# A change to a kernel

A Trainium2 kernel in raw Bass. Each change is traced through the code before it is run; then its result is given, and at the end why.

## The inputs

From the reference program:

~~~python
kernel_name = 'mk_gnn_resnorm_d4_gnn_r16_839b92'
~~~

The reference program's inputs, by name, type and shape:

~~~text
x: float32 [6250, 256]
src: int32 [106250]
dst: int32 [106250]
edge_weight: float32 [106250]
L0_gnn_w_self: float32 [256, 256]
L0_gnn_w_neigh: float32 [256, 256]
L1_gnn_W1: float32 [3, 256, 256]
L1_gnn_b1: float32 [3, 256]
L1_gnn_W2: float32 [3, 256, 256]
L1_gnn_b2: float32 [3, 256]
L1_gnn_eps: float32 [3]
L1_gnn_gamma: float32 [3, 256]
L1_gnn_beta: float32 [3, 256]
L2_gnn_W_gc: float32 [256, 256]
L2_gnn_b_gc: float32 [256]
L2_gnn_W_res: float32 [256, 256]
L2_gnn_b_res: float32 [256]
L2_gnn_Wg: float32 [256, 64]
L2_gnn_bg: float32 [64]
L2_gnn_w1: float32 [64, 256, 512]
L2_gnn_b1: float32 [64, 512]
L2_gnn_w2: float32 [64, 512, 256]
L2_gnn_b2: float32 [64, 256]
L2_gnn_gamma: float32 [256]
L2_gnn_beta: float32 [256]
L3_gnn_weight: float32 [256, 256]
L3_gnn_learnable_diag: float32 [256]
L3_gnn_bias: float32 [256]
~~~

## The kernel

This version passes the check below. Parts that the changes do not touch are left out, as marked.

~~~python
import itertools
import concourse.bass as bass
from concourse import mybir
from contextlib import ExitStack
N = 6250
E = 106250
D = 256
P = 128
NT = -(-N // P)
LAST = N - (NT - 1) * P
NPAD = NT * P
QT = 4
NQ = -(-NT // QT)
QW = QT * D
EP = 125
EC = E // EP
HALF = 6
ROUND = 2 * HALF
ER = -(-EC // (2 * ROUND)) * 2
NCH = (-(-((E + (P - 1) * NT) // P) // HALF) | 1) * HALF
NH = NCH // HALF
NR = (NH + 1) // 2
EW = NCH
# ... lines 24 to 37 left out
def general(nc, ctx, a, out, PS):
    f32, i32, u32, bf16 = mybir.dt.float32, mybir.dt.int32, mybir.dt.uint32, mybir.dt.bfloat16
# ... lines 40 to 44 left out
    def sem(name):
        s = ctx.enter_context(nc.semaphore(f"general_{name}"))
        numbers.append(s.num)
        return s
# ... lines 49 to 55 left out
    X = sb("X", NT * D)
    Hb = sb("Hb", NT * D)
    ACC = sb("ACC", NT * D)
    ring = sb("ring", 4 * QW)
    pick = sb("pick", 2 * QW)
    REC = sb("REC", NCH * 4)
# ... lines 62 to 92 left out
    def bank(b, w=512, off=0):
        return PS[:, b * 512 + off:b * 512 + off + w]
    Z = ring[:, 0:2 * QW]
# ... lines 96 to 127 left out
    s_hist = [sem(f"histogram_halves{n}_done") for n in range(4)]
# ... lines 129 to 147 left out
    s_fin = sem("outputs_final")
# ... lines 149 to 171 left out
    s_cu = sem("combined")
# ... lines 173 to 176 left out
    s_bns = sem("batch_root_made")
# ... lines 178 to 190 left out
    OHL = [hcols(n)[:, 0:HALF * P // 2].bitcast(bf16).rearrange("p (c m) -> p c m", c=HALF) for n in (0, 2, 12, 13)]
    OHH = [hcols(n)[:, 512:512 + (HALF * NT + 1) // 2].bitcast(bf16)[:, 0:HALF * NT].rearrange("p (c m) -> p c m", c=HALF)
# ... lines 193 to 215 left out
        def link(self, ins):
            ins.then_inc(self.s, 1)
            self.at = self.at + 1
            self.n += 1
            wait(self.e, self.s, self.at) if self.alone else self.e.wait_ge(self.s, self.at)
            self.alone = False
# ... lines 222 to 234 left out
    def groups(e, steps=None, per=0):
        last = NT - (NQ - 1) * QT
        yield 0, QT, QT
        if steps is None:
            with e.Fori(1, NQ - 2) as q:
                yield q, QT, QT
        else:
            yield from ((q, QT, QT) for q in steps.loop(1, NQ - 2, per))
        yield NQ - 2, QT, last
        yield NQ - 1, last, 0
# ... lines 245 to 260 left out
    def part(buf, q, nt):
        return at(buf, q * QW, nt * D)
    def tiles(v, nt):
        return v.rearrange("p (t d) -> p t d", t=nt)
    def vec(n, nt):
        return VEC[:, n * D:(n + 1) * D].unsqueeze(1).broadcast_to((P, nt, D))
# ... lines 267 to 302 left out
        mm = nc.tensor.matmul
# ... lines 304 to 355 left out
        for q, nt, nxt in groups(pe):
# ... lines 357 to 382 left out
        for q, nt, _ in groups(act):
# ... lines 384 to 389 left out
        for q, nt, _ in groups(act):
# ... lines 391 to 472 left out
        for q, nt, _ in groups(dve):
# ... lines 474 to 482 left out
        for q, nt, _ in groups(dve, V, 6):
# ... lines 484 to 693 left out
    def general_pe(pe):
        mm = nc.tensor.matmul
# ... lines 696 to 716 left out
        def hist_half(b, i, h, first):
            pe.wait_ge(s_oh[2 * b + h], i)
            for j in range(HALF):
                last = mm(bank(6 + b, NT), OHL[2 * b + h][:, j, :], OHH[2 * b + h][:, j, :], start=first and j == 0, stop=False,
                          skip_group_check=True)
# ... lines 722 to 817 left out
    def general_act(act):
        S = Steps(act, s_act)
# ... lines 820 to 854 left out
        def normalise(key, q, nt, dst, second=0):
# ... lines 856 to 931 left out
    def general_dve(dve):
        V = Steps(dve, s_dve)
# ... lines 934 to 1002 left out
        A = Steps(dve, s_sorta)
# ... lines 1004 to 1018 left out
        def one_hot(b, i, h, n):
            hi, lo = ((HI, LO), (SHI, SLO))[b]
            c = (i - 1) * ROUND + h * HALF
            if n == 0:
                if not (fixed(i) and i == 1):
                    dve.wait_ge(s_hist[2 * b + h], i - 1)
                l3 = at(lo, c, HALF).unsqueeze(2).broadcast_to((P, HALF, P))
                v.tensor_tensor(OHL[2 * b + h], iota[:, :].unsqueeze(1).broadcast_to((P, HALF, P)), l3, ALU.is_equal)
            else:
                h3 = at(hi, c, HALF).unsqueeze(2).broadcast_to((P, HALF, NT))
                v.tensor_tensor(OHH[2 * b + h], iota[:, 0:NT].unsqueeze(1).broadcast_to((P, HALF, NT)), h3,
                                ALU.is_equal).then_inc(s_oh[2 * b + h], 1)
# ... lines 1031 to 1041 left out
        def add_half(k, i, h, more=True):
# ... lines 1043 to 1046 left out
            for j, t in enumerate(at_tile):
# ... lines 1048 to 1051 left out
                slot = h * HALF + j
                v.tensor_tensor(ACC[:, DS(t, D)], ACC[:, DS(t, D)], PS[:, slot * D:(slot + 1) * D], ALU.add).then_inc(s_acc, 1)
# ... lines 1054 to 1067 left out
        def statistics(key, q, nt, second=0):
# ... lines 1069 to 1081 left out
        def consume(k, q, nt):
            dve.wait_ge(s_mm, q + NQ * k + 1)
            if k == 4:
                dve.wait_ge(s_gate, q + 1)
                v.tensor_copy(part(ACC, q, nt), U[:, 0:nt * D]).then_inc(s_u, 1)
# ... lines 1087 to 1089 left out
            if not (fixed(q) and q == 0):
                dve.wait_ge(s_fin, q + NQ * k)
# ... lines 1092 to 1105 left out
            if k in (1, 2, 3):
# ... lines 1107 to 1110 left out
                if k < 3:
                    v.tensor_scalar(part(Hb, q, nt), U[:, 0:nt * D], 0.0, None, ALU.max).then_inc(s_fin, 1)
# ... lines 1113 to 1116 left out
        for k in range(PASSES):
# ... lines 1118 to 1120 left out
            if k:
                dve.wait_ge(s_fin, NQ * k)
# ... lines 1123 to 1140 left out
            if k == 0:
                dve.wait_ge(s_hist[0], NR - 1)
                chunk_tiles(V, 1)
            if k == 1:
                for n in range(1, 4):
                    dve.wait_ge(s_hist[n], NR - 1)
# ... lines 1147 to 1167 left out
WT = 18
# ... lines 1169 to 1172 left out
ENDB = -(-ROWS // P)
GC = 3
GT = WT // GC
SLOTS = 9
MORE = 3
RING = (SLOTS + MORE) // GC
RS = D + 4
CW = 3 * WT
STORED = 24
# ... lines 1182 to 1188 stand in the diff
DSTEPS = GT * (len(SPARSE[1]) - 2)
APART = 9
SORTED1 = 13
SHORT = {0: 0, 1: 2, 2: 4, 3: 5, 4: 6, 5: 7, 6: 9, 8: 10, 9: 11}
BINNED = [(0, t) for t in DENSE] + [(1 if j < SORTED1 else 3, t) for j, t in enumerate(SPARSE[1])]
BIN_AT = [APART * i for i in range(ND)] + [3 + 11 * (i % SORTED1) for i in range(NT - ND)]
BUILT = [(0, t) for t in DENSE] + [(5, t) for t in WEIGHTED[5]]
PACE = GT * (NT - len(WEIGHTED[5])) // len(WEIGHTED[5]) - 1
BUILD_AT = [APART * i for i in range(ND)] + [PACE * i for i in range(len(WEIGHTED[5]))]
SUMMED = [(k, t) for k in (0, 5) for t in WEIGHTED[k]]
NB = 13
OXN = 12
OWN = 3
QN = 7
QA = 4
QB = [NT * n // QN for n in range(QN + 1)]
HEAD = QB[QA]
HEAD_PACE = (4, 1, 1, 1, 1, 6, 7, 7)
TAIL = len(HEAD_PACE)
# ... lines 1208 to 1214 stand in the diff
RP = 2 * D
HST = RP + 2
PL = NT * HST
# ... lines 1218 to 1221 left out
BIN = 64
BC = 26
STOREB = 21
MCR = 120
# ... lines 1226 to 1235 stand in the diff
def widened_at(k, e):
    i, x = divmod(e, XN)
    b = i * NT + XB[x]
# ... lines 1239 to 1241 left out
def freed_at(k, q):
    i, n = divmod(q, QN)
    return widened_at(k, i * XN + max(x for x in range(XN) if XB[x] < QB[n + 1]))
# ... lines 1245 to 1276 left out
for _k in range(1, 5):
    _at = 0
    for _r in range(RBG):
        _stored = max(SEQ[_k - 1][PLACE[_k - 1][t]][0] for t in range(3 * _r, min(3 * _r + 3, NT))) + OFFSETS[_k - 1]["S"]
        _at = max(_at + 1, _stored + 2, (GROUPS[0] - 6 if _k == 1 else DSTEPS + 1) + _r)
        REBUILD[_k][_at] = _r
FIN_BN = 4 * NT
FIN_5 = FIN_BN + NQ
LN_BN = 5 * NT
LN_5 = LN_BN + NQ
FIRST_ROWS = 30
HCH = 18
# ... lines 1289 to 1295 stand in the diff
for _k in DENSE_PASSES:
    for _e in range(ND * XN):
        WIDEN.setdefault(widened_at(_k, _e), []).append((_k, _e))
    for _q in range(QA, ND * QN):
        REFILL.setdefault(freed_at(_k, _q - QA), []).append((_k, _q))
def gnn(nc, a, out):
    f32, i32, u32, bf16 = mybir.dt.float32, mybir.dt.int32, mybir.dt.uint32, mybir.dt.bfloat16
# ... lines 1303 to 1306 left out
    with ctx:
        PS = ctx.enter_context(nc.psum_tensor("PS", [P, 8 * 512], f32))
# ... lines 1309 to 1316 left out
        def sem(name):
            return fast.enter_context(nc.semaphore(name))
# ... lines 1319 to 1331 left out
        HH = sb("HH", 3 * NT * D)
        ACC, Hb, X = (HH[:, n * NT * D:(n + 1) * NT * D] for n in range(3))
# ... lines 1334 to 1336 left out
        def rounded(name, at, cols):
            return nc.alloc_sbuf_tensor_at(name, [P, cols], f32r, offset=base + 4 * at)
        WIDE_AT = -(-PL // 8) * 8
        BB = -(-(WIDE_AT + XA * XW) // 8) * 8
# ... lines 1341 to 1344 left out
        REC = sb("REC", NCH * 4)
# ... lines 1346 to 1359 left out
        LANES1 = sb("LANES1", P, bf16)[:, :]
# ... lines 1361 to 1407 left out
        s_un = sem("bins_unpacked")
# ... lines 1409 to 1413 left out
        s_slot = [pool_sem(f"slot{j}_gathered") for j in range(SLOTS + MORE)]
# ... lines 1415 to 1421 left out
        s_bw = sem("weighted_banks_done")
# ... lines 1423 to 1451 left out
        s_fin = sem("outputs_final")
        s_tab = sem("tables_stored")
        s_oh = sem("source_one_hots_built")
        s_hist = sem("source_histograms_done")
# ... lines 1456 to 1485 left out
        s_cu = sem("combined")
        s_bnv = sem("batch_vectors_loaded")
        s_cen = sem("rows_centred")
# ... lines 1489 to 1494 stand in the diff
        def bank(b, w=512, off=0):
            return PS[:, b * 512 + off:b * 512 + off + w]
        R = REC[:, 0:NCH * 3].bitcast(i32).rearrange("p (t f j) -> p t f j", t=NT, f=3)
# ... lines 1498 to 1516 left out
        HB = BB + 2 * NT * BC + 8 * WT + 3 * WT + 5 * WT // 2 + 2 * NT * (WT + 1) + 2 * NT + WT * BC * 5 // 2 + 8 * BC
# ... lines 1518 to 1520 left out
        spot, limit = [0], [PL]
        def scratch(cols, dt=f32):
            v = HH[:, spot[0]:spot[0] + cols]
            spot[0] += cols
            assert spot[0] <= limit[0]
            return v.bitcast(dt) if dt != f32 else v
        iota1 = scratch(2 * P)
        iota1b = scratch(P, bf16)
        UP = scratch(2)
        WXS = [scratch(2 * P) for _ in range(OWN)]
        WXD = [scratch(4 * P) for _ in range(OWN)]
        AW32 = [scratch(4 * P) for _ in range(OWN)]
# ... lines 1533 to 1539 stand in the diff
        X0 = HH[:, spot[0]:spot[0] + NT * D]
        X0_AT = spot[0]
        assert X0_AT + NT * D <= PL
        spot[0], limit[0] = BB, HB
        B5ALL = scratch(2 * NT * BC)
        B5 = B5ALL.rearrange("p (f s c) -> p f s c", f=2, s=NT)
        BS = [scratch(WT), scratch(WT), bank(7, WT, 256)] + [scratch(WT) for _ in range(6)]
        BSI = [scratch(WT, i32) for _ in range(3)]
        LAM, COLB = bank(7, WT, 288), bank(7, WT, 320)
        FLDB = scratch(5 * WT // 2, bf16).rearrange("p (f k) -> p f k", f=5)
        FLDP = bank(7, 5 * WT, 352).rearrange("p (f k) -> p f k", f=5)
        NONE = bank(7, 1, 448)
        OHCU = scratch(2 * NT * (WT + 1))
        OHB = OHCU[:, 0:NT * (WT + 1)].rearrange("p (s k) -> p s k", s=NT)
# ... lines 1554 to 1566 stand in the diff
        ENDS = HH[:, S0 + NCH * 4:S0 + NCH * 4 + 8].bitcast(i32)
        ENDH = HH[:, S0 + NCH * 4 + 8:S0 + NCH * 4 + 16]
        GE = HH[:, S0 + NCH * 4 + 16:S0 + NCH * 4 + 16 + ENDB * NT].rearrange("p (b t) -> p b t", b=ENDB)
        PADW = 173
        PADT = [HH[:, S0 + NCH * 4 + 512 + n * PADW:S0 + NCH * 4 + 512 + (n + 1) * PADW].bitcast(i32) for n in range(2)]
        GROW = HH[:, S0 + NCH * 4 + 1024:S0 + NCH * 4 + 1024 + P].bitcast(i32)
        GLT = HH[:, S0 + NCH * 4 + 1024 + P:S0 + NCH * 4 + 1024 + 2 * P]
        RIDX = HH[:, S0 + NCH * 4 + 1536:S0 + NCH * 4 + 1537].bitcast(u32)
        LIM = HH[:, S0 + NCH * 4 + 1537:S0 + NCH * 4 + 1538]
# ... lines 1576 to 1588 left out
        BU = [ring[:, j * QW:(j + 1) * QW] for j in range(2)]
        BST, BMV, BSM = ([ring[:, 8 * D + j * 64 + lo:8 * D + j * 64 + lo + w] for j in range(2)] for lo, w in ((0, 24), (24, 8), (32, 16)))
        GW = NT * NE
        spot[0], limit[0] = BB, AB_AT - 5 * D
# ... lines 1593 to 1617 left out
        spot[0] = 0
# ... lines 1619 to 1625 left out
        PI = [packing(BC, i32) for _ in range(4)]
# ... lines 1627 to 1640 left out
            def link(self, ins):
                ins.then_inc(self.s, 1)
                self.at = self.at + 1
                self.n += 1
                wait(self.e, self.s, self.at) if self.alone else self.e.wait_ge(self.s, self.at)
                self.alone = False
# ... lines 1647 to 1653 left out
        def groups():
            return [(q, min(QT, NT - q * QT)) for q in range(NQ)]
# ... lines 1656 to 1668 left out
        def part(buf, q, nt):
            return at(buf, q * QW, nt * D)
        def tile(buf, q):
            return buf[:, q * D:(q + 1) * D]
        def tiles(v, nt):
            return v.rearrange("p (t d) -> p t d", t=nt)
        def vec(n, nt):
            return VEC[:, n * D:(n + 1) * D].unsqueeze(1).broadcast_to((P, nt, D))
# ... lines 1677 to 1761 left out
        def pair_at(u, pos):
            own = BUILT[u][1] // 4
            return ([m for m in range(NB - 1) if m != own] + [NB - 1, own])[pos]
# ... lines 1765 to 1770 left out
        def weighted_bank(u, pos):
            return 4 + (2 * ((NB * u + pos) % 2) if BUILT[u][0] == 5 else 0)
# ... lines 1773 to 1805 left out
        def _(sp):
# ... lines 1807 to 1812 left out
            whole = ENDB - 1
# ... lines 1814 to 1850 left out
            for d0 in range(0, NT, 7):
                starts = load_values(sp, STI, d0, 7, FLEN - CAPT)
                for d in range(d0, d0 + 7):
                    if d >= 4:
                        sp.wait_ge(s_r[d % 4], 16 * (d // 4))
                    sp.dma_start(R[:, d], frows[:, DS(starts[d - d0], CAPT)].rearrange("f (p j) -> p f j", p=P)).then_inc(s_r[d % 4], 16)
                if d0 == 0:
                    sp.dma_start(tiles(X0[:, 0:(NT - 1) * D], NT - 1),
                                 a["x"][0:(NT - 1) * P, :].rearrange("(t p) d -> p t d", p=P)).then_inc(s_x, 16)
                    sp.dma_start(X0[0:LAST, (NT - 1) * D:NT * D], a["x"][(NT - 1) * P:N, :]).then_inc(s_x, 16)
            def store_block(i):
                sp.wait_ge(s_be, NB * (i + 1))
                sp.dma_start(a_dram[i], AST[i % 2][:, 0:NT * P]).then_inc(s_as[i % 2], 16)
            def store_row(k, p):
# ... lines 1865 to 1872 left out
                sp.wait_ge(s_fin, fin_count(k, p) + 1)
                sp.dma_start(out[q * P:q * P + n, :], tile(Hb, q)[0:n, :]).then_inc(s_out, 16)
            def store_features(p):
                q = tile_at(3, p)
                sp.wait_ge(s_fin, fin_count(3, p) + 1)
# ... lines 1878 to 1897 left out
            def load_quarter(k, a):
# ... lines 1899 to 1903 left out
                sp.dma_start(AB[n % QA][:, 0:w], a_dram[i][:, QB[q] * P:QB[q + 1] * P]).then_inc(s_al[n % QA], 16)
            def load_rows(k, r):
                n = rebuilt(k, r)
                if r == 0 and k == 1:
                    for j in range(2):
                        sp.wait_ge(s_as[j], 16 * len(range(j, ND, 2)))
                    sp.wait_ge(s_wq, NB * len(WEIGHTED[0]))
                wait_planes(sp, rows_needed(k, r))
                if r == 0 and k > 1:
                    sp.wait_ge(s_dq, XN * ND * (k - 1))
# ... lines 1914 to 1922 left out
            for k in range(5):
# ... lines 1924 to 1931 left out
                if k == 3:
                    sp.wait_ge(s_hist, NHG)
                for g in range(STEPS[k]):
                    if k < 4 and g == (GROUPS[0] - 8 if k == 0 else DSTEPS):
                        if k == 0:
                            for j in range(2):
                                sp.wait_ge(s_as[j], 16 * len(range(j, ND, 2)))
# ... lines 1939 to 1972 left out
            for e in range(NE):
# ... lines 1974 to 1986 left out
                sp.dma_start(B2B[j], a["L2_gnn_b2"][e:e + 1, :].broadcast_to((P, D))).then_inc(s_wl[e % WBUF], 16)
# ... lines 1988 to 2009 left out
            for q, nt in groups():
                sp.wait_ge(s_fin, q + FIN_BN + 1)
                rows = tables[5][q * QT * P:(q * QT + nt) * P, :]
                sp.dma_start(rows.rearrange("(t p) d -> p t d", p=P), tiles(part(X, q, nt), nt)).then_inc(s_tab, 16)
            weights(5)
            for g in range(STEPS[5]):
                for u, n in build_step(5, g):
                    if n == 0:
                        v = u - ND
                        if v >= 2:
                            sp.wait_ge(s_un, v - 1)
# ... lines 2021 to 2035 left out
        def _(pool):
# ... lines 2037 to 2052 left out
            def gather(k, g):
# ... lines 2054 to 2059 left out
                for j in range(GC):
                    c = g % GT * GC + j
                    at_rows = IDX5[:, t * WT + c:t * WT + c + 1] if k == 5 else R[:, t, 1, c:c + 1].bitcast(u32)
                    slot = n % RING * GC + j
                    dense = k in DENSE_PASSES
                    to = slot_row(k, slot, 0, RP).bitcast(f32) if dense else slot_row(k, slot, 0, D)
                    pool.indirect_dma_start(to, None, planes[k] if dense else tables[k],
                                            bass.IndirectOffsetOnAxis(ap=at_rows, axis=0)).then_inc(s_slot[slot], 16)
# ... lines 2068 to 2087 left out
                pool.wait_ge(s_ys[j], 16 * (MCR // MB))
            for n in range(2 * NT):
                t, s = n // 2, n % 2
                if n >= 8:
# ... lines 2092 to 2097 stand in the diff
                gather(5, g)
            with pool.If(capacity_exceeded(pool) == 1):
                pool.wait_ge(s_out, 16 * NT)
                pool.drain().then_inc(s_here, 1)
# ... lines 2102 to 2106 left out
        def _(pe):
# ... lines 2108 to 2121 left out
            def products(k, g):
# ... lines 2123 to 2127 left out
                for i in range(GC):
                    slot = n % RING * GC + i
                    c = g % GT * GC + i
                    pe.wait_ge(s_slot[slot], slot_count(k, n, slot))
# ... lines 2132 to 2177 left out
            def blocks_of(u, pos, b, sources, targets, slot):
                m, t = pair_at(u, pos), BUILT[u][1]
                spare = (slot - 1) % len(sources)
                for j in range(1 if m == NB - 1 else 2):
                    w = P if m == NB - 1 else 2 * P
                    own = 2 * m + j == t // 2
                    last = mm(bank(b, w, j * 2 * P), sources[slot][:, j * P:(j + 1) * P], targets[slot][:, j * 2 * P:j * 2 * P + w],
                              start=True, stop=not own, skip_group_check=True)
                    for c, half in ((0, 1), (1, 0), (1, 1)) if own else ():
                        o = (2 * c + half) * P
# ... lines 2188 to 2193 stand in the diff
                pe.wait_ge(s_oxd, f + 1)
                if f >= 2:
                    pe.wait_ge(s_be, f - 1)
                blocks_of(u, pos, 5 + f % 2, OXS, OXD, f % OXN).then_inc(s_bb, 1)
            def weighted_blocks(u, pos):
                f = NB * weighted(u) + pos
                if BUILT[u][0] == 0:
                    pe.wait_ge(s_wp, f + 1)
                else:
                    pe.wait_ge(s_oxs, NB * u + pos + 1)
                    pe.wait_ge(s_oxd, NB * u + pos + 1)
# ... lines 2205 to 2211 stand in the diff
                if v == 0 and pos == 0:
                    pe.wait_ge(s_x, 32)
                if pos == 0 and SUMMED[v][0] == 0 and v:
# ... lines 2215 to 2218 left out
                sources = bins_of(pair_at(u, pos))
# ... lines 2220 to 2223 left out
            def block_build(u, n):
                if BUILT[u][0] == 0:
# ... lines 2226 to 2229 left out
                        weighted_blocks(u, pos)
                    for pos in weighted_places(u, n - 3):
                        weighted_products(u, pos)
# ... lines 2233 to 2239 stand in the diff
                n = nth(k, p)
                pe.wait_ge(s_z, n + 1)
                if k == 0 and p == 0:
# ... lines 2243 to 2350 left out
            for n in range(2 * NT):
# ... lines 2352 to 2354 left out
                mm(bank(1, P), OHHI[:, n * P:(n + 1) * P], c, start=n == 0, stop=n == 2 * NT - 1, skip_group_check=True).then_inc(s_inv, 1)
# ... lines 2356 to 2405 left out
            pe.wait_ge(s_cu, 2)
            mm(bank(3, D), ones[:, :], tile(ACC, 0), start=True, stop=True).then_inc(s_bnm, 1)
            for t in range(NT):
                pe.wait_ge(s_csq, t + 1)
                lanes = onesl[:, :] if t == NT - 1 else ones[:, :]
                mm(bank(0, D), lanes, CEN[t % 4], start=t == 0, stop=t == NT - 1, skip_group_check=True)
                mm(bank(1, D), lanes, CSQ[t % 4], start=t == 0, stop=t == NT - 1, skip_group_check=True).then_inc(s_bnm, 1)
            pe.wait_ge(s_xf, 64)
            for q, nt in groups():
# ... lines 2415 to 2420 left out
                if q == 0:
                    pe.wait_ge(s_bns, 3)
# ... lines 2423 to 2434 left out
        def _(act):
            S = Steps(act, s_act)
# ... lines 2437 to 2474 left out
            def normalise(k, p):
# ... lines 2476 to 2488 left out
                last.then_inc(s_fin, 1)
# ... lines 2490 to 2494 left out
            def block_copies(u, n):
# ... lines 2496 to 2503 left out
                for pos in weighted_places(u, n - 2) if weighted(u) is not None else ():
                    f = NB * weighted(u) + pos
                    w = len(bins_of(pair_at(u, pos))) * P
                    act.wait_ge(s_bw, f + 1)
                    if f >= OWN:
                        act.wait_ge(s_wq, f - OWN + 1)
                    fn(AW32[f % OWN][:, 0:w], bank(weighted_bank(u, pos), w), ACT.Copy).then_inc(s_bwe, 1)
            def keep_bins(b):
# ... lines 2512 to 2514 left out
                for half in range(2):
                    lanes = slice(half * BIN, (half + 1) * BIN)
# ... lines 2517 to 2521 left out
                fn(B5[:, :, t, BC - 1:BC], new[:, :, BC - 1:BC], ACT.Copy).then_inc(s_bin, 1)
            def source_one_hots(u, pos):
                f = NB * u + pos
                m = pair_at(u, pos)
                if BUILT[u][0] == 0:
# ... lines 2527 to 2530 left out
                    to, lanes = OXS[f % OXN], BINS[u % 2]
                else:
                    if pos == 0:
# ... lines 2534 to 2540 stand in the diff
                fn(to, to, ACT.Relu, bias=ones[:, 0:1], scale=-1.0).then_inc(s_oxs, 1)
            def weighted_one_hots(u, pos):
                fw = NB * weighted(u) + pos
                f = NB * u + pos
                act.wait_ge(s_oxs, f + 1)
                act.wait_ge(s_oxd, f + 1)
                if fw >= OWN:
                    act.wait_ge(s_bw, fw - OWN + 2)
                m = pair_at(u, pos)
# ... lines 2550 to 2571 left out
            def one_pass(k):
                for g in range(STEPS[k]):
# ... lines 2574 to 2581 left out
                    for of, e in WIDEN.get((k, g), []):
                        widen(of, e)
                    for u, n in build_step(k, g):
                        block_copies(u, n)
# ... lines 2586 to 2594 stand in the diff
                        if name in ("Q", "Q2"):
# ... lines 2596 to 2602 stand in the diff
                            keep_bins(b)
                    for u, n in build_step(k, g):
                        block_one_hots(u, n)
            for k in range(5):
# ... lines 2607 to 2620 left out
            def first_weights(c):
                wait(act, s_here_w, needs[c])
                fn(W1S[c % 2], HH[:, DS(slots[c] + W_AT, 2 * HID)], ACT.Copy).then_inc(s_w1, 1)
# ... lines 2624 to 2655 left out
            act.wait_ge(s_bns, 1)
            fn(row(2), row(2), ACT.Sqrt).then_inc(s_bns, 1)
            for q, nt in groups():
# ... lines 2659 to 2666 left out
                last.then_inc(s_fin, 1)
# ... lines 2668 to 2676 left out
        def _(dve):
# ... lines 2678 to 2687 left out
            v.tensor_tensor(GE, iota[:, 0:NT].unsqueeze(1).broadcast_to((P, ENDB, NT)),
                            ENDH[:, 0:ENDB].unsqueeze(2).broadcast_to((P, ENDB, NT)), ALU.is_gt).then_inc(s_setup, 1)
# ... lines 2690 to 2700 left out
            def picks(k, g):
# ... lines 2702 to 2708 left out
                for j in range(GC):
                    c = t * WT + g % GT * GC + j
                    slot = n % RING * GC + j
# ... lines 2712 to 2719 left out
            def sort_into_bins(b, n):
                of, t = BINNED[b]
                dl, own, s1, rank, over, base, most, valid, rest_ = BS
# ... lines 2723 to 2725 left out
                if n == 0:
# ... lines 2727 to 2751 left out
                    v.tensor_reduce(BCNT, ohs, AX.X, ALU.add).then_inc(s_bd, 1)
# ... lines 2753 to 2776 left out
                if n == 7:
# ... lines 2778 to 2780 left out
                    v.tensor_tensor(MVF, OHC.unsqueeze(2).broadcast_to((P, WT, 5, BC)),
                                    FLDP.rearrange("p f k -> p k f").unsqueeze(3).broadcast_to((P, WT, 5, BC)), ALU.mult).then_inc(s_bd, 1)
                if n == 10:
                    dve.wait_ge(s_bp, 2 * b + 2)
                    bins = BINS[b % 2]
                    if b >= 2:
                        dve.wait_ge(s_bin, b - 1)
                        dve.wait_ge(s_oxs, NB * min(b - 1, ND))
                        before = [u for u in range(min(b - 1, ND)) if weighted(u) is not None]
                        if before:
                            dve.wait_ge(s_wp, NB * len(before))
# ... lines 2792 to 2799 left out
                    v.tensor_tensor(bins[:, 2, :], bins[:, 2, :], moved(1), ALU.add).then_inc(s_bd, 1)
            def block_build(u, n):
                of, t = BUILT[u]
                v_ = weighted(u)
                if of == 5 and n == 2:
                    i = u - ND
                    dve.wait_ge(s_raw[i % 2], raw_count(i % 2, i))
                    if i >= 2:
                        dve.wait_ge(s_oxs, NB * (u - 1))
                    raw, bins = RAW5[i % 2], BINS5[i % 2]
                    whole, low, high = UNI
                    V.link(v.tensor_copy(whole, raw[:, 0:BC]))
# ... lines 2812 to 2820 stand in the diff
                    m = pair_at(u, pos)
                    if of == 0:
                        if pos == 0:
# ... lines 2824 to 2828 left out
                    else:
                        fw = NB * v_ + pos
                        dve.wait_ge(s_bw, fw - OWN + 2)
                    for j in range(2):
                        c = slice(2 * m + j, 2 * m + j + 1)
# ... lines 2834 to 2841 stand in the diff
                codes, weight = CRAW[:, 0, t, :], CRAW[:, 1, t, :]
                whole, low, lane, tile_of = PI
                if n == 0:
                    dve.wait_ge(s_b5l, 16)
                    V.link(v.tensor_copy(whole, codes))
                    v.tensor_scalar(low, whole, 255, None, ALU.bitwise_and)
                    v.tensor_scalar(lane, whole, 8, P - 1, ALU.arith_shift_right, ALU.bitwise_and)
                    v.tensor_scalar(tile_of, whole, 15, None, ALU.arith_shift_right)
# ... lines 2850 to 2871 left out
                if n == 2:
# ... lines 2873 to 2875 left out
                    v.tensor_tensor(CMV, COC.unsqueeze(2).broadcast_to((P, BC, 6, WT)),
                                    FLD.rearrange("p f k -> p k f").unsqueeze(3).broadcast_to((P, BC, 6, WT)), ALU.mult).then_inc(s_cp, 1)
# ... lines 2878 to 2887 left out
            def low_part(k, p):
                m = new_row(k, p)
                dve.wait_ge(s_fin, fin_count(k, p) + 1)
                wait_planes(dve, m, [m % HNB])
# ... lines 2892 to 2904 stand in the diff
                    sort_into_bins(b, n)
                for u, n in build_step(k, g):
                    block_build(u, n)
# ... lines 2908 to 2920 left out
                if k == 3:
                    if g == 0:
                        dve.wait_ge(s_hist, NHG)
# ... lines 2924 to 2929 left out
                if k == 4:
                    if g == DSTEPS:
                        dve.wait_ge(s_dq, XN * ND * 4)
                    lane_one_hots(lanes_at(g))
                    if g == 2:
# ... lines 2935 to 2941 left out
                        v.tensor_reduce(HELD5, OWN5.rearrange("p (s c) -> p s c", s=NT), AX.X, ALU.add).then_inc(s_bad, 1)
# ... lines 2943 to 2984 left out
            def finish(k, p):
# ... lines 2986 to 2997 left out
                if n >= 2:
                    dve.wait_ge(s_fin, fin_count(k, p) - 1)
# ... lines 3000 to 3014 left out
            def rescale(k, p):
# ... lines 3016 to 3025 left out
                if k < 3:
                    wait_planes(dve, m, [m % HNB])
                    v.tensor_scalar(new_row_at(m), u, 0.0, None, ALU.max).then_inc(s_fin, 1)
# ... lines 3029 to 3079 left out
            def one_pass(k):
# ... lines 3081 to 3087 left out
                for g in range(STEPS[k]):
# ... lines 3089 to 3117 left out
                    if k == 0 and g == GROUPS[0] - 10:
                        for j in range(2):
                            dve.wait_ge(s_as[j], 16 * len(range(j, ND, 2)))
                        dve.wait_ge(s_wq, NB * len(WEIGHTED[0]))
# ... lines 3122 to 3141 left out
            v.tensor_tensor(RT[:, 0:NT], SECOND, BEST, ALU.subtract).then_inc(s_gap, 1)
# ... lines 3143 to 3183 left out
            for n in range(2 * NT):
                if n >= OHN:
                    dve.wait_ge(s_inv, n - OHN + 1)
                v.tensor_scalar(OHC5[:, n % OHN * P:(n % OHN + 1) * P], iotab, CHUNK[:, n:n + 1], None, ALU.is_equal).then_inc(s_ohc, 1)
# ... lines 3188 to 3214 left out
            for n in range(2 * NT):
# ... lines 3216 to 3219 left out
                if n:
                    dve.wait_ge(s_cu, n)
                v.scalar_tensor_tensor(tile(ACC, t), ring[:, n % 8 * D:(n % 8 + 1) * D], G12[:, s * NT + t:s * NT + t + 1], tile(ACC, t),
                                       ALU.mult, ALU.add).then_inc(s_cu, 1)
# ... lines 3224 to 3226 left out
                if s == 1:
                    dve.wait_ge(s_cu, n + 1)
                    if t >= 4:
                        dve.wait_ge(s_bnm, t - 2)
                    v.tensor_tensor(CEN[t % 4], tile(ACC, t), row(3), ALU.subtract).then_inc(s_cen, 1)
# ... lines 3232 to 3234 left out
            V.link(v.tensor_scalar(mean, bank(0, D), 1.0 / N, None, ALU.mult))
            V.link(v.tensor_tensor(square, mean, mean, ALU.mult))
            V.link(v.scalar_tensor_tensor(square, bank(1, D), 1.0 / N, square, ALU.mult, ALU.subtract))
            v.tensor_scalar(row(2), square, 0.0, LN_EPS, ALU.max, ALU.add).then_inc(s_bns, 1)
            V.link(v.tensor_tensor(mean, mean, row(3), ALU.add))
            dve.wait_ge(s_bns, 2)
            V.link(v.reciprocal(row(2), row(2)))
            V.link(v.tensor_tensor(row(2), row(2), row(0), ALU.mult))
            V.link(v.tensor_tensor(mean, mean, row(2), ALU.mult))
# ... lines 3244 to 3254 stand in the diff
                    last = v.tensor_tensor(u[:, h * D:h * D + w], u[:, h * D:h * D + w], bank(4 + q % 2 * 2 + h // 2, w), ALU.add)
                V.link(last)
                for t in range(nt):
# ... lines 3258 to 3274 left out
            dve.wait_ge(s_fin, FIN_5)
# ... lines 3276 to 3304 left out
~~~

## The check

Each version is built for the chip and then run in the instruction-level simulator with its race detector on. The run must end, and the outputs must be finite and agree with the reference within bounds. A version can fail by a data race, a semaphore race, a deadlock, NaN or inf, wrong values, a read of memory that it has not written, or a refusal by the build. The simulator fills memory that was never written with NaN and refuses most reads of bytes that still belong to an earlier tile.

## Change 1, to the kernel above

~~~diff
--- before.py
+++ after.py
@@ -1182,7 +1182,7 @@
 DENSE = [t for t in range(NT - 2) if t * STORED // (NT - 2) != (t + 1) * STORED // (NT - 2)]
 ND = len(DENSE)
 DENSE_PASSES = (1, 2, 3, 4)
-WEIGHTED = {0: DENSE[1:16:2], 5: sorted(DENSE[1::2] + DENSE[6:7])}
+WEIGHTED = {0: DENSE[1:16:2], 5: sorted(DENSE[1::2] + DENSE[6:7] + DENSE[16:17])}
 SPARSE = [[t for t in range(NT) if t not in (DENSE if k in DENSE_PASSES else WEIGHTED[k])] for k in range(PASSES)]
 GROUPS = [GT * len(SPARSE[k]) for k in range(PASSES)]
 GBASE = [sum(GROUPS[:k]) for k in range(PASSES + 1)]
@@ -1208,7 +1208,7 @@
 HEAD_AT = [x for x, n in enumerate(HEAD_PACE) for _ in range(n)]
 assert len(HEAD_AT) == HEAD
 AW = max(b - a for a, b in zip(QB, QB[1:])) * P // 4
-XB = sorted({b for a, e in zip(QB, QB[1:]) for b in (a, (a + e + 1) // 2)} | {NT})
+XB = sorted(set(QB))
 XN = len(XB) - 1
 XA = 3
 XW = max(b - a for a, b in zip(XB, XB[1:])) * P
@@ -1226,10 +1226,10 @@
 WBUF = 8
 PACK_AT = [1 + 25 * i // 8 for i in range(len(SPARSE[5]))]
 LASTB = {0: 26, 5: 7 + PACE}
-OFFSETS = [dict(Z=1, T=2, L=3, A=4, F=5, Q=6, F2=7, N=8, R=9, S=10)] + \
-    [dict(O=-1, Z=1, T=2, H=3, L=4, F=5, Q=6, F2=7, R=8, S=9)] * 2 + \
-    [dict(O=-1, Z=1, T=2, H=3, L=4, X=4, F=5, Q=6, F2=7, Q2=8, F3=9, N=9, R=10, S=11)] + \
-    [dict(O=-1, Z=1, T=2, L=4, F=5, GT=6, G=8, LG=9), dict(Z=1, T=2, L=3, F=4, Q=5, F2=6, N=7)]
+OFFSETS = [dict(Z=1, T=2, TC=2, L=3, A=4, F=5, Q=6, F2=7, N=8, R=9, S=10)] + \
+    [dict(O=-1, Z=1, T=2, TC=3, H=4, HC=5, L=6, F=7, Q=8, F2=9, R=10, S=11)] * 2 + \
+    [dict(O=-1, Z=1, T=2, TC=3, H=4, HC=5, L=6, X=6, F=7, Q=8, F2=9, Q2=10, F3=11, N=11, R=12, S=13)] + \
+    [dict(O=-1, Z=1, T=2, TC=3, L=4, F=5, GT=6, GC=7, G=8, LG=9), dict(Z=1, T=2, TC=3, L=4, F=5, Q=6, F2=7, N=8)]
 STEPS = [GROUPS[k] + max(9, *OFFSETS[k].values()) for k in range(PASSES)]
 def dense_step(b):
     return (b - HEAD) * DSTEPS // (ND * NT - HEAD) if b >= HEAD else -1
@@ -1289,7 +1289,7 @@
 NHG = NCH // HCH
 assert NHG * HCH == NCH
 ONES_AT = {4 + 2 * h: h for h in range(NHG)}
-COUNT_AT = {g + 1: h for g, h in ONES_AT.items()}
+COUNT_AT = {g + 2: h for g, h in ONES_AT.items()}
 assert max(COUNT_AT) < GROUPS[2]
 WIDEN = {}
 REFILL = {}
@@ -1489,6 +1489,7 @@
         s_csq = sem("centred_rows_squared")
         s_bnm = sem("batch_sums_done")
         s_bns = sem("batch_root_made")
+        s_bnu = sem("rows_scaled")
         fast.close()
         numbers, general_sp, general_pool, general_pe, general_act, general_dve = general(nc, ctx, a, out, PS)
         block = ctx.enter_context(nc.Block())
@@ -1533,7 +1534,10 @@
         RAW5 = [scratch(2 * BC) for _ in range(2)]
         BINS5 = [scratch(4 * BC).rearrange("p (f c) -> p f c", f=4) for _ in range(2)]
         UNI = [scratch(BC, i32) for _ in range(3)]
-        assert spot[0] <= NT * D
+        R_AT = -(-spot[0] // 8) * 8
+        SOURCES5 = rounded("last_pass_sources", R_AT, OWN * 2 * P)
+        TARGETS5 = [rounded(f"last_pass_targets{n}", R_AT + OWN * (2 + 4 * n) * P, OWN * 4 * P) for n in range(2)]
+        assert R_AT + OWN * 10 * P <= NT * D
         OXS = [scratch(P, bf16) for _ in range(OXN)]
         OXD = [scratch(2 * P, bf16) for _ in range(OXN)]
         AST = [scratch(BC * P // 2, u8) for _ in range(2)]
@@ -1554,13 +1558,14 @@
         CUB = OHCU[:, NT * (WT + 1):].rearrange("p (s k) -> p s k", s=NT)
         OHR = OHCU[:, 0:WT * P // 2].bitcast(bf16).rearrange("p (k m) -> p k m", k=WT)
         OHC = OHCU[:, WT * P // 2:WT * P // 2 + WT * BC // 2].bitcast(bf16).rearrange("p (k c) -> p k c", k=WT)
-        OHL = OHCU[:, 0:HCH * P // 2].bitcast(bf16).rearrange("p (c m) -> p c m", c=HCH)
-        OHH = OHCU[:, HCH * P // 2:HCH * P // 2 + HCH * NT // 2].bitcast(bf16).rearrange("p (c m) -> p c m", c=HCH)
         SLOP, SHIP = bank(7, HCH, 288), bank(7, HCH, 320)
         BCNT = scratch(NT)
         BSUM = scratch(NT)
         MVFR = scratch(WT * BC * 5 // 2)
         MVF = MVFR.bitcast(bf16).rearrange("p (k f c) -> p k f c", f=5, c=BC)
+        OHL = [b[:, 0:HCH * P // 2].bitcast(bf16).rearrange("p (c m) -> p c m", c=HCH) for b in (OHCU, MVFR)]
+        OHH = [b.bitcast(bf16).rearrange("p (c m) -> p c m", c=HCH)
+               for b in (OHCU[:, HCH * P // 2:HCH * P // 2 + HCH * NT // 2], HH[:, HB + 2 * EW:HB + 2 * EW + HCH * NT // 2])]
         RANKS = MVFR[:, 0:WT * NT].rearrange("p (k s) -> p k s", k=WT)
         BINS = [scratch(4 * BC).rearrange("p (f c) -> p f c", f=4) for _ in range(2)]
         S0 = BB
@@ -2092,6 +2097,12 @@
                     pool.wait_ge(s_cu, n - 7)
                 pool.indirect_dma_start(ring[:, n % 8 * D:(n % 8 + 1) * D], None, ys_dram,
                                         bass.IndirectOffsetOnAxis(ap=GI[:, s * NT + t:s * NT + t + 1], axis=0)).then_inc(s_slot[n % 8], 16)
+            pool.wait_ge(s_cu, 2 * NT)
+            pool.wait_ge(s_bns, 3)
+            for q, nt in groups():
+                if q >= 2:
+                    pool.wait_ge(s_fin, FIN_BN + q - 1)
+                pool.tensor_tensor(tiles(BU[q % 2][:, 0:nt * D], nt), tiles(part(ACC, q, nt), nt), vec(2, nt), ALU.mult).then_inc(s_bnu, 1)
             pool.wait_ge(s_cmp, len(SPARSE[5]))
             pool.wait_ge(s_tab, 16 * NQ)
             for g in range(GROUPS[5]):
@@ -2188,6 +2199,22 @@
                         last = mm(bank(b, P, j * 2 * P + t % 2 * P), sources[spare][:, c * P:(c + 1) * P], targets[spare][:, o:o + P],
                                   start=False, stop=c == half == 1, skip_group_check=True)
                 return last
+            def last_pass_blocks(u, pos, b, slot):
+                m, t = pair_at(u, pos), BUILT[u][1]
+                spare = (slot - 1) % OWN
+                source = lambda s, c: SOURCES5[:, (2 * s + c) * P:(2 * s + c + 1) * P]
+                target = lambda n, s, o, w: TARGETS5[n][:, s * 4 * P + o:s * 4 * P + o + w]
+                for j in range(1 if m == NB - 1 else 2):
+                    w = P if m == NB - 1 else 2 * P
+                    own = 2 * m + j == t // 2
+                    for n in range(2):
+                        last = mm(bank(b, w, j * 2 * P), source(slot, j), target(n, slot, j * 2 * P, w),
+                                  start=n == 0, stop=n == 1 and not own, skip_group_check=True)
+                    for c, half in ((0, 1), (1, 0), (1, 1)) if own else ():
+                        for n in range(2):
+                            last = mm(bank(b, P, j * 2 * P + t % 2 * P), source(spare, c), target(n, spare, (2 * c + half) * P, P),
+                                      start=False, stop=c == half == n == 1, skip_group_check=True)
+                return last
             def count_blocks(u, pos):
                 f = NB * u + pos
                 pe.wait_ge(s_oxs, f + 1)
@@ -2205,7 +2232,10 @@
                 ahead = 2 if BUILT[u][0] == 5 and pos + NB * (u - ND) >= 2 else 1
                 if f >= ahead:
                     pe.wait_ge(s_bwe, f + 1 - ahead)
-                blocks_of(u, pos, weighted_bank(u, pos), WXS, WXD, f % OWN).then_inc(s_bw, 1)
+                if BUILT[u][0] == 0:
+                    blocks_of(u, pos, weighted_bank(u, pos), WXS, WXD, f % OWN).then_inc(s_bw, 1)
+                else:
+                    last_pass_blocks(u, pos, weighted_bank(u, pos), f % OWN).then_inc(s_bw, 1)
             def weighted_products(u, pos):
                 v = weighted(u)
                 f = NB * v + pos
@@ -2233,7 +2263,7 @@
             def histogram(g):
                 pe.wait_ge(s_oh, g + 1)
                 for j in range(HCH):
-                    last = mm(bank(7, NT), OHL[:, j, :], OHH[:, j, :], start=g == 0 and j == 0,
+                    last = mm(bank(7, NT), OHL[g % 2][:, j, :], OHH[g % 2][:, j, :], start=g == 0 and j == 0,
                               stop=g == NHG - 1 and j == HCH - 1, skip_group_check=True)
                 last.then_inc(s_hist, 1)
             def transposes(k, p):
@@ -2534,7 +2564,7 @@
                         act.wait_ge(s_un, u - ND + 1)
                     fw = NB * weighted(u) + pos
                     act.wait_ge(s_bw, fw - OWN + 2)
-                    to, lanes = WXS[fw % OWN], BINS5[(u - ND) % 2]
+                    to, lanes = SOURCES5[:, fw % OWN * 2 * P:(fw % OWN + 1) * 2 * P], BINS5[(u - ND) % 2]
                 for j in range(2):
                     last = fn(to[:, j * P:(j + 1) * P], iota[:, :], ACT.Square, bias=lanes[:, 1, 2 * m + j:2 * m + j + 1], scale=-1.0)
                 S.link(last)
@@ -2586,9 +2616,9 @@
                     for name, p in events(k, g):
                         if name == "Z" and k == 0:
                             operand(p)
-                        if name == "T":
+                        if name == "TC":
                             copy_transposes(k, p)
-                        if name == "H":
+                        if name == "HC":
                             hidden(k, p)
                         if name == "A":
                             norms(p)
@@ -2596,7 +2626,7 @@
                             root(k, p, name == "Q2")
                         if name == "N":
                             normalise(k, p)
-                        if name == "GT":
+                        if name == "GC":
                             gate_copy(p)
                     for b, n in bin_step(k, g):
                         if n == 11:
@@ -2812,9 +2842,10 @@
                     v.tensor_scalar(low, whole, 255, None, ALU.bitwise_and)
                     V.link(v.tensor_scalar(high, whole, 8, None, ALU.arith_shift_right))
                     V.link(v.tensor_scalar(whole, high, P - 1, None, ALU.bitwise_and))
+                    v.tensor_copy(bins[:, 1, :], whole)
+                    V.link(v.tensor_scalar(bins[:, 2, :].bitcast(i32), raw[:, BC:2 * BC].bitcast(i32), -4096, None, ALU.bitwise_and))
                     v.tensor_scalar(bins[:, 0, :], low, UP[:, t % 2:t % 2 + 1], None, ALU.add)
-                    v.tensor_copy(bins[:, 1, :], whole)
-                    v.tensor_copy(bins[:, 3, :], raw[:, BC:2 * BC]).then_inc(s_un, 1)
+                    v.tensor_tensor(bins[:, 3, :], raw[:, BC:2 * BC], bins[:, 2, :], ALU.subtract).then_inc(s_un, 1)
                     dve.wait_ge(s_un, i + 1)
                 for pos in one_hot_places(u, n):
                     f = NB * u + pos
@@ -2834,8 +2865,15 @@
                         if of == 0:
                             last = v.tensor_scalar(OXD[f % OXN][:, j * 2 * P:(j + 1) * 2 * P], iota1b, BINS[u % 2][:, 0, c], None, ALU.is_equal)
                         else:
-                            last = v.tensor_scalar(WXD[fw % OWN][:, j * 2 * P:(j + 1) * 2 * P], iota1, BINS5[(u - ND) % 2][:, 0, c], BINS5[(u - ND) % 2][:, 3, c],
+                            at_target = fw % OWN * 4 * P + j * 2 * P
+                            last = v.tensor_scalar(TARGETS5[0][:, at_target:at_target + 2 * P], iota1, BINS5[(u - ND) % 2][:, 0, c], BINS5[(u - ND) % 2][:, 2, c],
                                                    ALU.is_equal, ALU.mult)
+                    if of == 5:
+                        for j in range(2):
+                            c = slice(2 * m + j, 2 * m + j + 1)
+                            at_target = fw % OWN * 4 * P + j * 2 * P
+                            last = v.tensor_scalar(TARGETS5[1][:, at_target:at_target + 2 * P], iota1, BINS5[(u - ND) % 2][:, 0, c],
+                                                   BINS5[(u - ND) % 2][:, 3, c], ALU.is_equal, ALU.mult)
                     last.then_inc(s_oxd, 1)
             def compact(i, n):
                 t = SPARSE[5][i]
@@ -2892,13 +2930,13 @@
                 V.link(v.tensor_scalar(new_low_at(m).bitcast(i32), new_row_at(m).bitcast(i32), -4096, None, ALU.bitwise_and))
                 v.tensor_tensor(new_low_at(m), new_row_at(m), new_low_at(m), ALU.subtract).then_inc(s_low, 1)
             def one_hot(g):
-                if g:
-                    dve.wait_ge(s_hist, g)
+                if g >= 2:
+                    dve.wait_ge(s_hist, g - 1)
                 c = slice(g * HCH, (g + 1) * HCH)
                 v.tensor_copy(SLOP, SLO[:, c])
                 V.link(v.tensor_copy(SHIP, SHI[:, c]))
-                v.tensor_tensor(OHL, LANES1.unsqueeze(1).broadcast_to((P, HCH, P)), SLOP.unsqueeze(2).broadcast_to((P, HCH, P)), ALU.is_equal)
-                v.tensor_tensor(OHH, LANES1[:, 0:NT].unsqueeze(1).broadcast_to((P, HCH, NT)),
+                v.tensor_tensor(OHL[g % 2], LANES1.unsqueeze(1).broadcast_to((P, HCH, P)), SLOP.unsqueeze(2).broadcast_to((P, HCH, P)), ALU.is_equal)
+                v.tensor_tensor(OHH[g % 2], LANES1[:, 0:NT].unsqueeze(1).broadcast_to((P, HCH, NT)),
                                 SHIP.unsqueeze(2).broadcast_to((P, HCH, NT)), ALU.is_equal).then_inc(s_oh, 1)
             def background(k, g):
                 for b, n in bin_step(k, g):
@@ -3244,11 +3282,9 @@
             v.tensor_tensor(row(1), row(1), mean, ALU.subtract).then_inc(s_bns, 1)
             def batch_statistics(q, nt):
                 u, st, mv, sm = BU[q % 2], BST[q % 2], BMV[q % 2], BSM[q % 2]
-                if q >= 2:
-                    dve.wait_ge(s_fin, FIN_BN + q - 1)
-                V.link(v.tensor_tensor(tiles(u[:, 0:nt * D], nt), tiles(part(ACC, q, nt), nt), vec(2, nt), ALU.mult))
                 if q:
                     batch_scales(q - 1, QT)
+                dve.wait_ge(s_bnu, q + 1)
                 dve.wait_ge(s_bnm, NT + 2 + q)
                 for h in range(0, nt, 2):
                     w = min(2, nt - h) * D
~~~

### Trace

1. Hunks in order.
 - `WEIGHTED[5]` gains `DENSE[16]`; `SPARSE[5]`, `GROUPS[5]` and `PACE` follow.
 - `XB = sorted(set(QB))`: wide pieces are whole quarters; `XN`, `XW`, `BB`, `HB` move.
 - `OFFSETS`: new events `TC`, `HC`, `GC`, with later offsets and longer `STEPS`.
 - `COUNT_AT` goes from `g + 1` to `g + 2`.
 - New semaphore `s_bnu`.
 - `SOURCES5`, `TARGETS5` are added in `HH`, with a new assert.
 - `OHL`, `OHH` become pairs, in `OHCU`, `MVFR` and `HH` at `HB + 2 * EW`.
 - Pool multiplies `ACC` by `vec(2, nt)` into `BU`.
 - `last_pass_blocks` is added on the PE; `weighted_blocks` selects it.
 - `histogram` indexes the pairs by `g % 2`.
 - ACT writes `SOURCES5` and handles the renamed events.
 - DVE splits the weight into `bins[2]` and `bins[3]` and writes both targets.
 - `one_hot` waits `s_hist >= g - 1`, only from g = 2.
 - `batch_statistics` loses its multiply and its `s_fin` wait, and gains a wait on `s_bnu`.

2. Constants. NT = 49, ND = 24, NCH = 882, NHG = 49. `DENSE[1::2]` has 12 tiles; indices 6 and 16 are even, so both are new: 14 weighted, 35 sparse, `GROUPS[5]` = 210, `PACE` = 6*35//14 - 1 = 14 (was 15). The last build starts at 182, and 182 + LASTB (21) = 203 is below 219. `one_hot_places` and `weighted_places` are left out. What is printed closes.

3. Do the moved regions fit? XW = 7*128 = 896, so `XA * XW` = 2688 against 1536. PL = 49*514 = 25186, WIDE_AT = 25192, BB = 27880. HB = BB + 2548 + 144 + 54 + 45 + 1862 + 98 + 1170 + 208 = 34009. The second `OHH` starts at 34009 + 1764 = 35773 and ends at 36214, inside HH's 37632 columns. `AB_AT` and the users of `HB + 2 * EW` are left out. `OHL[1]` takes 1152 of MVFR's 1170 columns. No overrun is shown.

4. Last-pass operands. Scratch before `OXS`: 256 + 128 + 2 + 768 + 1536 + 1536 + 104 + 208 + 78 = 4616, so R_AT = 4616. Sources take 768, each target 1536, ending at 8456, under NT*D = 12544. Does `OXS`, which starts at 4616 too, collide? Its printed writers and the printed reader `count_blocks` belong to builds with `BUILT[u][0] == 0`; `SOURCES5` is written only for pass 5, after `s_bw` has reached 103 (fw = 104 waits fw - 1). The overlap is separated by time.

5. Is a slot of three reused safely? Item fw writes slot fw%3. Item fw-3 read it as own, and item fw-2 as `spare`. Both ACT and DVE wait `s_bw >= fw - 1`, which counts items 0 to fw-2. `s_oxd` is raised by the write to `TARGETS5[1]`, the last of four. The extra `start=False` matmuls cover columns already written by the group's start. This closes.

6. Unpacking. `V.link` completes `bins[:, 2, :]` before `raw - bins[2]`; `whole` and `low` are complete by the earlier links. `s_un` sits on the last reader of `raw`, and DVE waits `s_un >= i + 1` before the targets. High plus low equals the weight. The same mask is used in `low_part`. Closed.

7. Events. For passes 1 to 3, T is at 2 and TC at 3, H at 4 and HC at 5, L at 6: each consumer stands a step after its producer. `REBUILD` reads `OFFSETS["S"]`, so it moves too. The buffer depths of these stages are left out, so nothing more is concluded.

8. Pool multiply. Can it overwrite `ring` too early? `BU` covers the eight tiles gathered for combining; Pool waits `s_cu >= 98`, their last reads. `s_bns >= 3` follows the linked writes of `row(2)`. For q = 2, `s_fin >= FIN_BN + 1` frees `BU[0]`. Both operands are in SBUF, legal for GPSIMD. DVE waits `s_bnu >= q + 1`, which carries the `s_fin` order over. `batch_scales(q - 1, QT)` now runs without the former link in front; whether the preceding statistics were linked lies in lines left out. Undecided.

9. Histogram pair, SBUF side. `one_hot(2)` writes `OHL[0]` and `OHH[0]` and waits `s_hist >= 1`, so histogram 0 has read them. A middle trip g = 24 waits 23, histograms 0 to 22; the buffer's last user is 22. The last, g = 48, waits 47 and needs 46. SBUF buffers are safe.

10. PSUM side. What else did the old `dve.wait_ge(s_hist, g)` protect? `SLOP, SHIP = bank(7, HCH, 288), bank(7, HCH, 320)` remain single and in PSUM bank 7. The histogram accumulates there too: `mm(bank(7, NT), OHL[g % 2]...)`. Formerly every histogram before g had finished when `v.tensor_copy(SLOP, SLO[:, c])` wrote the bank, and histogram g waited for `s_oh >= g + 1`, after the last read. The two engines took strict turns.

11. Trips with the new wait. `one_hot(1)` has no wait: it writes columns 288..305 and 320..337 of bank 7 while histogram 0, released by `s_oh` = 1, may be writing columns 0..48 on all 128 partitions. `one_hot(24)` waits 23, leaving histogram 23 unordered; `one_hot(48)` leaves histogram 47. The schedule does not separate them: `ONES_AT` puts `one_hot(h)` at step 4+2h and `COUNT_AT` puts `histogram(h-1)` at 4+2(h-1)+2 = 4+2h, the same step. The two `is_equal` instructions also read bank 7, over 2304 and 882 elements, so the exposed window is long.

12. Do disjoint columns help? The Trainium skill's PSUM page says collisions go by bank and 32-partition quadrant, disjoint columns included, and that hardware does not arbitrate. Both accesses span all quadrants. Could another wait order them indirectly? The DVE steps between are partly left out, but no printed wait of `one_hot` covers histogram g-1, and no change adds one.

13. Weighing. The slot and buffer reuse checked in steps 5, 8 and 9 closes. The double buffering covered the SBUF one-hots but not the staging columns in bank 7. That removes the only printed ordering between DVE accesses and PE writes in one bank, 48 times in pass 2, well before the pass-5 changes. The forecast is a PSUM bank conflict between `one_hot(g)` and `histogram(g - 1)`. An unseen wait could still order them.

Verdict before the run: it fails with a data race (chance of passing: 20 in 100).

### Result

The version failed with a data race.

~~~text
PsumBankConflict: PSUM bank conflict (core 0): DVE WRITE(PS) and the earlier PE WRITE(PS) both use PSUM bank 7, partitions 0-31, and nothing orders them: the earlier instruction is PE instruction #6901 and engine DVE is only synchronized with PE instructions through #6879.
Prior Instruction I-29123 :  PE Matmult out=[dt.float32@PS_set+3584:[[4096, 128], [1, 49]]] in=[dt.bfloat16@HH_set+64087:[[75264, 128], [1, 49]], dt.bfloat16@HH_set+62494:[[75264, 128], [1, 128]]] start_tensor_calc=False stop_tensor_calc=False tile_size=(128, 128) tile_position=(0, 0) 
Current Instruction I-79887 : DVE TensorCopy out=[dt.float32@PS_set+3872:[[4096, 128], [1, 18]]] in=[dt.float32@HH_set+34027:[[37632, 128], [1, 18]]] 
~~~

## Trying a fix

Steps 10 to 13 found this fault. The message's DVE TensorCopy writes 18 columns at PS 3872, which is `SLOP`, while the PE matmul accumulates 49 columns at PS 3584, both in bank 7. A repair can remove the DVE accesses to that bank while keeping the early `one_hot`: compare directly against `SLO` and `SHI`.

~~~diff
--- before.py
+++ after.py
@@ -2934,9 +2934,7 @@
                     dve.wait_ge(s_hist, g - 1)
                 c = slice(g * HCH, (g + 1) * HCH)
-                v.tensor_copy(SLOP, SLO[:, c])
-                V.link(v.tensor_copy(SHIP, SHI[:, c]))
-                v.tensor_tensor(OHL[g % 2], LANES1.unsqueeze(1).broadcast_to((P, HCH, P)), SLOP.unsqueeze(2).broadcast_to((P, HCH, P)), ALU.is_equal)
+                v.tensor_tensor(OHL[g % 2], LANES1.unsqueeze(1).broadcast_to((P, HCH, P)), SLO[:, c].unsqueeze(2).broadcast_to((P, HCH, P)), ALU.is_equal)
                 v.tensor_tensor(OHH[g % 2], LANES1[:, 0:NT].unsqueeze(1).broadcast_to((P, HCH, NT)),
-                                SHIP.unsqueeze(2).broadcast_to((P, HCH, NT)), ALU.is_equal).then_inc(s_oh, 1)
+                                SHI[:, c].unsqueeze(2).broadcast_to((P, HCH, NT)), ALU.is_equal).then_inc(s_oh, 1)
             def background(k, g):
                 for b, n in bin_step(k, g):
~~~

With the staging copies gone, `one_hot` touches only SBUF, where the paired outputs and `s_hist >= g - 1` suffice, so it cannot meet a histogram in bank 7. The operands are the same float32 slices the copies read, and no space is added. The removed link served only the copies, though a left-out line may rely on its count. The larger risk is a hidden fault in the pass-5 operands, the moved regions or the Pool multiply. Chance of passing: 70 in 100.

The patched version passed the check.

The pass confirms that, without the staging copies, the early `one_hot` and the paired buffers run cleanly in the simulator; it was not run on a chip. The patch cures the fault: the DVE now reads `SLO` and `SHI` directly, and no wait was added. The message shows `SLO` in `HH`, which is SBUF; the definition of `SHI` is in lines left out, so its place in SBUF is taken from its pairing with `SLO`. It gives up only the staging in PSUM, whose definition of `SLOP, SHIP` stays behind unused by any printed line. That no left-out line relied on the removed link was a guess, which the run bears out.

## Why change 1 failed

The Trainium skill's PSUM page gives the rule: two engines must be ordered per bank and quadrant, disjoint columns included.

In the passing kernel `if g: dve.wait_ge(s_hist, g)` protected the bank as well as the SBUF one-hots.

A chip would be harmed if the accesses overlapped: the page gives `PSUM_COLLISION`, wrong reads and mostly dropped VectorE writes. That was not run.

The trace in hindsight. Steps 10 to 12 decided it: the old wait also guarded bank 7.

Step 13 is false in "removes the only printed ordering": `pe.wait_ge(s_oh, g + 1)` still orders `histogram(g)` after `one_hot(g)`, and `s_hist >= g - 1` still orders histograms up to g - 2 before `one_hot(g)`. Only the order after `histogram(g - 1)` was lost, 48 times, as counted.

The doubts left in steps 2, 3, 7 and 8 (left-out places, `AB_AT` and the users of `HB + 2 * EW`, stage depths, the link before `batch_scales`) rested on unseen lines. The patched version keeps all those edits, the second one-hot buffers included, so the simulator accepts them; this settles nothing on a chip.

To carry over. When a wait is relaxed because SBUF buffers were doubled, list everything else that wait guarded, PSUM staging columns included, and check them by bank and quadrant against every access of another engine, reads as well as writes.
